# A change to a kernel

A Trainium2 kernel in Tile. Each change is traced through the code before it is run; then its result is given, and at the end why.

## The inputs

The reference program's inputs, by name, type and shape:

~~~text
x: float32 [32, 8, 256, 256]
L0_conv_K_local: float32 [8, 1, 3, 3]
L0_conv_Wp: float32 [128, 8, 3, 3]
L0_conv_bp: float32 [128]
L0_conv_Wu: float32 [8, 128, 1, 1]
L0_conv_bu: float32 [8]
L0_conv_Wg1: float32 [8, 24, 3, 3]
L0_conv_bg1: float32 [8]
L0_conv_Wg2: float32 [8, 8, 1, 1]
L0_conv_bg2: float32 [8]
L1_conv_weight: float32 [8, 8, 3, 3]
L1_conv_bias: float32 [8]
L2_conv_weight: float32 [8, 8, 3, 3]
L2_conv_bias: float32 [8]
L3_conv_weight: float32 [1, 1, 5, 5]
~~~

## The kernel

This version passes the check below.

~~~python
from contextlib import ExitStack
import numpy as np
import concourse.bass as bass
import concourse.tile as tile
from concourse import mybir
from concourse._compat import with_exitstack
F32 = mybir.dt.float32
BF16 = mybir.dt.bfloat16
AF = mybir.ActivationFunctionType
ALU = mybir.AluOpType
AX = mybir.AxisListType
PSUM = bass.MemoryType.PSUM
DRAM = bass.MemoryType.DRAM
P = 128
C = 8
H = W = 256
HB = 16
RB = H // HB
HP, WP = H + 2, W + 2
NPX = RB * W
NCH = NPX // 512
PW = 8
TY, TX = H // RB, W // PW
SY = TY + 1
SN = (TX + 2) * SY + 1
AT = SY + 1
RN = TX * SY - 1
RINGS = (
    (0, 16, PW - 1, PW, -SY, 1, 0),
    (16, 16, 0, PW, SY, 1, 0),
    (32, 8, (RB - 1) * PW, 1, -1 - SY, 3, SY),
    (56, 8, 0, 1, 1 - SY, 3, SY),
)
RING = 80
CP = 6
HALF = CP // 2
RQ = 4
BLOCK = 7.4
STEPS = 15
R_, EPS_, BETA_ = 3.9, 0.3, 0.15
FLOOR = -1.0e12
ROUND = 12582912.0
MAX_Q = 127.0
def window(ap, offset, dims):
    return bass.AP(ap.tensor, ap.offset + offset, [list(d) for d in dims])
@with_exitstack
def kernel_body(
    ctx, tc, x, patch, ring, taps, pick, wp, bp, wu, bu, wg1, wga, wgb, bg1, wg2, bg2, w1, b1, w2, b2, w3,
    w3h, eye, gavg, gavr, gsel, out,
):
    nc = tc.nc
    B = x.shape[0]
    keep = ctx.enter_context(tc.tile_pool(name="keep", bufs=1))
    dram = ctx.enter_context(tc.tile_pool(name="dram", bufs=1, space=DRAM))
    small = ctx.enter_context(tc.tile_pool(name="small", bufs=4))
    def const(pool, src, shape, name):
        t = pool.tile(shape, F32, name=name)
        nc.sync.dma_start(t, src)
        return t
    gavg_sb = const(keep, gavg, [P, P], "gavg_sb")
    gavr_sb = const(keep, gavr, [P, P], "gavr_sb")
    gsel_sb = const(keep, gsel, [P, 4], "gsel_sb")
    eye_sb = const(keep, eye, [P, P], "eye_sb")
    ones = keep.tile([P, P], F32, name="ones")
    nc.vector.memset(ones, 1.0)
    stat1 = keep.tile([P, B, 2], F32, name="stat1")
    peak1 = keep.tile([P, B], F32, name="peak1")
    x1_d = [dram.tile([P, NPX], F32, name=f"x1_d{b}") for b in range(B)]
    x3_d = [dram.tile([P, NPX], F32, name=f"x3_d{b}") for b in range(2)]
    def stats_parts(pool, bn, dst, avg, tag):
        mv = small.tile([P, 2], F32, name="mv")
        t = small.tile([P, 4], F32, name="t")
        u = small.tile([P, 4], F32, name="u")
        nc.vector.bn_aggr(mv, bn.rearrange("p a b -> p (a b)"))
        yield
        ps = pool.tile([P, 512], F32, name="ps", tag=tag)
        nc.tensor.matmul(ps[:, 0:1], avg, mv[:, 0:1], start=True, stop=True)
        nc.vector.tensor_copy(dst[:, 0:1], ps[:, 0:1])
        nc.vector.tensor_tensor(t[:, 0:1], mv[:, 0:1], dst[:, 0:1], ALU.subtract)
        nc.vector.tensor_tensor(t[:, 1:2], t[:, 0:1], t[:, 0:1], ALU.mult)
        nc.vector.tensor_tensor(t[:, 1:2], t[:, 1:2], mv[:, 1:2], ALU.add)
        yield
        ps2 = pool.tile([P, 512], F32, name="ps2", tag=tag)
        nc.tensor.matmul(ps2[:, 0:1], avg, t[:, 1:2], start=True, stop=True)
        nc.vector.tensor_scalar(u[:, 0:1], ps2[:, 0:1], 1e-5, None, ALU.add)
        yield
        nc.scalar.activation(u[:, 1:2], u[:, 0:1], AF.Sqrt)
        yield
        nc.vector.reciprocal(u[:, 2:3], u[:, 1:2])
        nc.vector.tensor_tensor(u[:, 2:3], u[:, 2:3], u[:, 0:1], ALU.mult)
        nc.vector.tensor_tensor(u[:, 3:4], u[:, 2:3], u[:, 1:2], ALU.add)
        nc.vector.tensor_scalar(u[:, 3:4], u[:, 3:4], 0.5, None, ALU.mult)
        nc.vector.reciprocal(dst[:, 1:2], u[:, 3:4])
    def group_stats(psum, bn, dst, avg):
        for _ in stats_parts(psum, bn, dst, avg, "ps"):
            pass
    def by_group(psum, st):
        sel = small.tile([P, 4, 2], F32, name="sel")
        for j in range(2):
            nc.vector.tensor_scalar(sel[:, :, j], gsel_sb, st[:, j : j + 1], None, ALU.mult)
        ps = psum.tile([P, 512], F32, name="ps")
        nc.tensor.matmul(ps[:, 0:8], ones, sel.rearrange("p a b -> p (a b)"), start=True, stop=True)
        got = small.tile([P, 4, 2], F32, name="got")
        nc.vector.tensor_copy(got.rearrange("p a b -> p (a b)"), ps[:, 0:8])
        return got
    def beside(queue, t, src, q):
        row, long = HB * WP, (HB - 1) * WP - 2
        for i, (p, to, at) in enumerate(((P - C, 1, 0), (0, 0, 1))):
            queue.dma_start(
                t[q + 24 * i : q + 24 * i + 24, :, :].rearrange("p k w -> p (k w)")[
                    :, to * WP : to * WP + long
                ],
                window(src, p * row + at * WP, [[row, C], [1, 3], [1, long]]),
            )
    def top(psum, t, name):
        m = small.tile([P, 1], F32, name=f"m_{name}")
        nc.vector.tensor_reduce(m, t, AX.X, ALU.max, apply_absolute_value=True)
        ps = psum.tile([P, 512], F32, name="ps")
        nc.tensor.matmul(ps[0:1, 0:P], m, eye_sb, start=True, stop=True)
        g = small.tile([1, 1], F32, name=f"g_{name}")
        nc.vector.tensor_reduce(g, ps[0:1, 0:P], AX.X, ALU.max)
        ps2 = psum.tile([P, 512], F32, name="ps2", tag="ps")
        nc.tensor.matmul(ps2[:, 0:1], ones[0:1, :], g, start=True, stop=True)
        got = keep.tile([P, 1], F32, name=f"top_{name}")
        nc.vector.tensor_copy(got, ps2[:, 0:1])
        return got
    with ExitStack() as es:
        wt = es.enter_context(tc.tile_pool(name="wt0", bufs=1))
        imp = es.enter_context(tc.tile_pool(name="im", bufs=2))
        qp = es.enter_context(tc.tile_pool(name="quarters", bufs=2))
        hp = es.enter_context(tc.tile_pool(name="h", bufs=3))
        ps_c = es.enter_context(tc.tile_pool(name="ps_c", bufs=3, space=PSUM))
        ps_n = es.enter_context(tc.tile_pool(name="ps_n", bufs=2, space=PSUM))
        psum = es.enter_context(tc.tile_pool(name="ps_a", bufs=3, space=PSUM))
        patch_sb = const(wt, patch, [P, CP, P], "patch_sb")
        ring_sb = const(wt, ring, [RING, CP, P], "ring_sb")
        taps_sb = const(wt, taps, [P, 9], "taps_sb")
        pick_sb = const(wt, pick, [P, P], "pick_sb")
        wp_sb = const(wt, wp, [72, P], "wp_sb")
        bp_sb = const(wt, bp, [P, 1], "bp_sb")
        wu_sb = const(wt, wu, [P, 4, 32], "wu_sb")
        bu_sb = const(wt, bu, [P, 1], "bu_sb")
        wg1_sb = const(wt, wg1, [P, 3, 3, P], "wg1_sb")
        wga_sb = const(wt, wga, [96, P], "wga_sb")
        wgb_sb = const(wt, wgb, [72, P], "wgb_sb")
        bg1_sb = const(wt, bg1, [P, 1], "bg1_sb")
        wg2_sb = const(wt, wg2, [P, P], "wg2_sb")
        bg2_sb = const(wt, bg2, [P, 1], "bg2_sb")
        for t in (patch_sb, ring_sb):
            flat = t.rearrange("p c m -> p (c m)")
            nc.vector.tensor_scalar(flat, flat, -R_ * (1.0 - BETA_) * EPS_, None, ALU.mult)
        nc.vector.tensor_scalar(taps_sb, taps_sb, -R_ * (1.0 - BETA_) * EPS_, None, ALU.mult)
        nc.vector.tensor_scalar(
            taps_sb[:, 4:5], taps_sb[:, 4:5], -R_ * (1.0 - BETA_) * (1.0 - EPS_), None, ALU.add
        )
        for c in range(CP):
            nc.vector.scalar_tensor_tensor(
                patch_sb[:, c, :], eye_sb, -R_ * (1.0 - BETA_) * (1.0 - EPS_), patch_sb[:, c, :],
                ALU.mult, ALU.add,
            )
        xbs = [wt.tile([P, RB, WP], F32, name=f"xb{i}") for i in range(2)]
        d2s = [wt.tile([P, RQ, W], F32, name=f"d2_{i}") for i in range(2)]
        nh = wt.tile([P, 8, WP], F32, name="nh")
        zero = wt.tile([C, WP], F32, name="zero")
        hbs = [wt.tile([72, 2, WP], F32, name=f"hb{i}") for i in range(2)]
        states = [wt.tile([P, HALF, SN], F32, name=f"state{i}") for i in range(2)]
        rings = [wt.tile([RING, HALF, SN], F32, name=f"rings{i}") for i in range(2)]
        flat = wt.tile([P, NPX], F32, name="flat")
        acc = wt.tile([P, RQ, W], F32, name="acc")
        sts = [[wt.tile([P, 2], F32, name=f"st{j}_{i}") for j in range(2)] for i in range(2)]
        strip = wt.tile([P, RQ + 2, WP], F32, name="strip")
        for t in (*xbs, nh, zero, *hbs, *states, *rings, strip):
            nc.gpsimd.memset(t, 0.0)
        xn_d = [dram.tile([C, HP, WP], F32, name=f"xn_d{i}") for i in range(3)]
        nr_d = [dram.tile([P, HB, WP], F32, name=f"nr_d{i}") for i in range(3)]
        cr_d = [dram.tile([P, HB, WP], F32, name=f"cr_d{i}") for i in range(3)]
        for t in xn_d:
            nc.sync.dma_start(
                window(t, 0, [[HP * WP, C], [(HP - 1) * WP, 2], [1, WP]]),
                nh[0:C, 0:2, :],
            )
        def inner(c):
            return states[c // HALF][:, c % HALF, AT : AT + TX * SY].rearrange("p (x y) -> p x y", y=SY)[:, :, 0:TY]
        def spread(half):
            long = (HALF - 1) * SN + RN
            state = states[half]
            row = state.ap[0][0]
            to = rings[half].rearrange("p c n -> p (c n)")
            for q, n, p, step, far, m, by in RINGS:
                at = p * row + AT + far
                dims = [[step * row, n]] + ([[by, m]] if m > 1 else []) + [[1, long]]
                nc.sync.dma_start(to[q : q + n * m, 0:long], window(state, at, dims))
        def edges():
            nc.sync.dma_start(strip[2:P, 0, 1 : 1 + W], strip[0 : P - 2, RQ, 1 : 1 + W])
            nc.sync.dma_start(strip[0 : P - 2, RQ + 1, 1 : 1 + W], strip[2:P, 1, 1 : 1 + W])
        def errands(b):
            four = [slice(r, r + 4) for r in range(0, RB, 4)]
            if b >= 0:
                xb = xbs[b % 2]
                for r in four:
                    nc.gpsimd.dma_start(
                        window(
                            xn_d[b % 3], (1 + r.start) * WP,
                            [[HP * WP, C], [RB * WP, HB], [1, 4 * WP]],
                        ),
                        xb[:, r, :].rearrange("p r w -> p (r w)"),
                    )
                    yield
            if b + 1 < B:
                xb, d2 = xbs[(b + 1) % 2], d2s[(b + 1) % 2]
                rows = x[b + 1].rearrange("c (k r) w -> (c k) r w", k=HB)
                for r in four:
                    nc.gpsimd.dma_start(xb[:, r, 1 : 1 + W], rows[:, r, :])
                    yield
                nc.gpsimd.dma_start(
                    d2.rearrange("p r w -> p (r w)"),
                    window(
                        x, ((b + 1) * C + CP) * H * W, [[RQ * W, H // RQ], [H * W, 2], [1, RQ * W]]
                    ),
                )
                yield
            if b >= 0:
                for r in four:
                    nc.gpsimd.dma_start(
                        window(
                            nr_d[b % 3], r.start // 4 * C * HB * WP,
                            [[WP, P], [4 * C * HB * WP, 4], [1, WP]],
                        ),
                        xbs[b % 2][:, r, :],
                    )
                    yield
            if b + 1 == B:
                return
            bn = small.tile([P, RB, 6], F32, name="bn0")
            for r in range(0, RB, 2):
                nc.vector.bn_stats(bn[:, r, :], xb[:, r, 1 : 1 + W])
                nc.vector.bn_stats(bn[:, r + 1, :], xb[:, r + 1, 1 : 1 + W])
                yield
            st, st2 = sts[(b + 1) % 2]
            for _ in stats_parts(ps_c, bn, st, gavg_sb, "psc"):
                yield
            yield
            ps = ps_c.tile([P, 512], F32, name="ps", tag="psc")
            nc.tensor.matmul(ps[:, 0:2], pick_sb, st, start=True, stop=True)
            nc.vector.tensor_copy(st2, ps[:, 0:2])
        def lattice(b, ahead):
            xb, d2 = xbs[b % 2], d2s[b % 2]
            st, st2 = sts[b % 2]
            xi = xb[:, :, 1 : 1 + W]
            own = strip[:, 1 : 1 + RQ, 1 : 1 + W]
            def tap(dy, dx):
                nc.vector.scalar_tensor_tensor(
                    acc, strip[:, dy : dy + RQ, dx : dx + W],
                    taps_sb[:, 3 * dy + dx : 3 * dy + dx + 1],
                    d2 if dy == 1 and dx == 0 else acc, ALU.mult, ALU.add,
                )
            nc.vector.tensor_scalar(
                flat.rearrange("p (x r w) -> p r x w", x=TX, r=RB),
                xi.rearrange("p r (x w) -> p r x w", w=PW),
                st[:, 0:1], st[:, 1:2], ALU.subtract, ALU.mult,
            )
            yield 5
            for t4 in range(TX // 4):
                ps = psum.tile([P, 512], F32, name="ps")
                for j in range(4):
                    nc.tensor.transpose(
                        ps[:, bass.ts(j, P)], flat[:, bass.ts(4 * t4 + j, P)], eye_sb
                    )
                nc.scalar.copy(flat[:, bass.ts(t4, 512)], ps)
                if t4 == 0:
                    nc.vector.tensor_scalar(
                        xi, xi, st[:, 0:1], st[:, 1:2], ALU.subtract, ALU.mult
                    )
                if t4 == 1:
                    nc.vector.tensor_scalar(
                        d2, d2, st2[:, 0:1], st2[:, 1:2], ALU.subtract, ALU.mult
                    )
                    nc.vector.scalar_tensor_tensor(own, d2, 1.0, d2, ALU.subtract, ALU.mult)
                    edges()
                yield 1
            dr = flat.rearrange("p (x c y) -> p c x y", x=TX, c=C)
            for c in range(CP):
                nc.vector.scalar_tensor_tensor(
                    inner(c), dr[:, c], 1.0, dr[:, c], ALU.subtract, ALU.mult
                )
                nc.scalar.mul(dr[:, c], dr[:, c], BETA_)
                if c == 0:
                    nc.scalar.mul(d2, d2, BETA_)
                if c % HALF == HALF - 1:
                    spread(c // HALF)
                yield 1.5
            yield 4
            for step in range(STEPS):
                for half in range(2):
                    mine = range(HALF * half, HALF * half + HALF)
                    pss = []
                    for c in mine:
                        ps = ps_c.tile([P, 512], F32, name="psc")
                        pss.append(ps.rearrange("p (x y) -> p x y", y=TY))
                        nc.tensor.matmul(pss[-1], patch_sb[:, c, :], inner(c), start=True, stop=False)
                    for c in mine:
                        nc.tensor.matmul(
                            pss[c % HALF], ring_sb[:, c, :],
                            rings[half][:, c % HALF, 0 : TX * SY].rearrange(
                                "p (x y) -> p x y", y=SY
                            )[:, :, 0:TY],
                            start=False, stop=True,
                        )
                    for c in mine:
                        nc.vector.scalar_tensor_tensor(
                            inner(c), pss[c % HALF], FLOOR, dr[:, c], ALU.max, ALU.add
                        )
                    for c in mine:
                        v = inner(c)
                        if step < STEPS - 1:
                            nc.vector.scalar_tensor_tensor(v, v, 1.0, v, ALU.subtract, ALU.mult)
                        else:
                            nc.vector.tensor_scalar(
                                dr[:, c], v, 0.0001, 1.0 - 0.0001, ALU.max, ALU.min
                            )
                    if step < STEPS - 1:
                        spread(half)
                    for dy in (1,) if half == 0 else (0, 2):
                        for dx in range(3):
                            tap(dy, dx)
                    if half == 1 and step < STEPS - 1:
                        nc.vector.tensor_scalar(acc, acc, FLOOR, None, ALU.max)
                        nc.vector.scalar_tensor_tensor(own, acc, 1.0, acc, ALU.subtract, ALU.mult)
                        edges()
                    if half == 1 and step == STEPS - 1:
                        nc.vector.tensor_scalar(own, acc, 0.0001, 1.0 - 0.0001, ALU.max, ALU.min)
                    next(ahead, None)
                    yield BLOCK
            for t4 in range(TX // 4):
                ps = psum.tile([P, 512], F32, name="ps")
                for j in range(4):
                    nc.tensor.transpose(
                        ps[:, bass.ts(j, P)], flat[:, bass.ts(4 * t4 + j, P)], eye_sb
                    )
                nc.vector.tensor_copy(
                    xb[0 : HB * CP, :, 1 + 32 * t4 : 33 + 32 * t4].rearrange(
                        "p r (x w) -> p r x w", w=PW
                    ),
                    ps[0 : HB * CP].rearrange("p (x r w) -> p r x w", x=4, r=RB),
                )
                yield 1
            for r in range(0, RB, 4):
                nc.gpsimd.dma_start(
                    window(
                        cr_d[b % 3], r // 4 * C * HB * WP,
                        [[WP, HB * CP], [4 * C * HB * WP, 4], [1, WP]],
                    ),
                    xb[0 : HB * CP, r : r + 4, :],
                )
            row = HB * WP
            for q in range(HB // RQ):
                for c in range(2):
                    at = (C * q + CP + c) * row
                    nc.sync.dma_start(
                        window(cr_d[b % 3], at, [[WP, HB], [4 * C * row, RQ], [1, WP]]),
                        window(
                            strip, (2 * q + c) * (RQ + 2) * WP + WP,
                            [[8 * (RQ + 2) * WP, HB], [WP, RQ], [1, WP]],
                        ),
                    )
        def beside_blocks(t, src, q, k0, n, slots):
            row = src.shape[1] * WP
            for i, (p, k) in enumerate(((P - C, k0 - 1), (0, k0 + 1))):
                to = t[q + 24 * i : q + 24 * i + 24, :, :].rearrange("p k w -> p (k w)")
                runs = []
                for j in range(n):
                    at = slots[k + j] if 0 <= k + j < HB else None
                    if runs and at is not None and runs[-1][2] is not None and at == runs[-1][2] + runs[-1][1]:
                        runs[-1][1] += 1
                    else:
                        runs.append([j, 1, at])
                for j, m, at in runs:
                    long = m * WP - 2
                    source, row_, start = (zero, WP, 0) if at is None else (src, row, p * row + at * WP)
                    nc.gpsimd.dma_start(
                        to[:, j * WP : j * WP + long],
                        window(source, start, [[row_, C], [1, 3], [1, long]]),
                    )
        place = [0]
        def gated():
            run = 8 * WP - 2
            SLOTS = [k % 8 for k in range(HB)]
            due = {}
            ims, sums = [], {}
            def load(n, half):
                b, r2 = divmod(n, NCH)
                im = imp.tile([72, 2, 8 * WP], F32, name="im")
                ims.append(im)
                for dy in range(3):
                    for k in range(2):
                        at = ((2 * r2 + k) * RB + 8 * half + dy) * WP
                        nc.gpsimd.dma_start(
                            im[24 * dy : 24 * dy + 24, k, 0:run],
                            window(xn_d[b % 3], at, [[HP * WP, C], [1, 3], [1, run]]),
                        )
                        yield
            def gate(n, quarter):
                b, r2 = divmod(n, NCH)
                k0 = 2 * r2
                if r2 % 2 == 0:
                    for name, t in (("xq", nr_d), ("cq", cr_d)):
                        quarter[name] = qp.tile([P, 4, WP], F32, name=name)
                        nc.gpsimd.dma_start(quarter[name], t[b % 3][:, k0 : k0 + 4, :])
                    quarter["ha"] = qp.tile([96, 4, WP], F32, name="ha")
                    for q, t in ((0, nr_d), (48, cr_d)):
                        beside_blocks(quarter["ha"], t[b % 3], q, k0, 4, range(HB))
                xc = hp.tile([P, 2, W], F32, name="xc", bufs=2)
                for k in range(2):
                    for j in range(4):
                        at = b * C * H * W + ((k0 + k) * RB + j) * W
                        nc.gpsimd.dma_start(
                            xc[32 * j : 32 * j + 32, k, :],
                            window(x, at, [[4 * W, 4], [H * W, C], [1, W]]),
                        )
                yield 0
                xq, cq, ha = (
                    quarter[i][:, 2 * (r2 % 2) : 2 * (r2 % 2) + 2, :] for i in ("xq", "cq", "ha")
                )
                pg = ps_n.tile([P, 512], F32, name="pg", tag="pn")
                o = pg.rearrange("p (k w) -> p k w", w=W)
                for s, src in enumerate((xq, cq, nh[:, k0 % 8 : k0 % 8 + 2, :])):
                    for dx in range(3):
                        nc.tensor.matmul(
                            o, wg1_sb[:, s, dx, :], src[:, :, dx : dx + W],
                            start=s == dx == 0, stop=False,
                        )
                    yield 2.6
                nc.tensor.matmul(o, wga_sb, ha[:, :, 0:W], start=False, stop=False)
                nc.tensor.matmul(o, wgb_sb, hbs[r2 % 2][:, :, 0:W], start=False, stop=True)
                g1 = hp.tile([P, 512], F32, name="g1", tag="gt", bufs=2)
                nc.scalar.activation(g1, pg, AF.Relu, bias=bg1_sb)
                yield 1.7
                pq = psum.tile([P, 512], F32, name="pq", tag="ps")
                nc.tensor.matmul(pq, wg2_sb, g1, start=True, stop=True)
                gt = hp.tile([P, 2, W], F32, name="gt", tag="gt", bufs=2)
                nc.scalar.activation(gt.rearrange("p r w -> p (r w)"), pq, AF.Sigmoid, bias=bg2_sb)
                yield 0.9
                if r2 == 0:
                    sums[b] = (
                        small.tile([P, NCH, 6], F32, name="bn"),
                        small.tile([P, 2, NCH], F32, name="ext"),
                    )
                bn, ext = sums[b]
                ci = cq[:, :, 1 : 1 + W]
                ni = nh[:, k0 % 8 : k0 % 8 + 2, 1 : 1 + W]
                df = hp.tile([P, 2, W], F32, name="df", bufs=1)
                nc.vector.tensor_tensor(df, ci, ni, ALU.subtract)
                nc.vector.tensor_tensor(gt, gt, df, ALU.mult)
                nc.vector.tensor_tensor(gt, gt, ni, ALU.add)
                nc.vector.tensor_tensor(xc, xc, gt, ALU.add)
                flat = xc.rearrange("p k w -> p (k w)")
                nc.vector.bn_stats(bn[:, r2, :], flat)
                nc.vector.tensor_reduce(ext[:, 0, r2 : r2 + 1], flat, AX.X, ALU.max)
                nc.vector.tensor_reduce(ext[:, 1, r2 : r2 + 1], flat, AX.X, ALU.min)
                nc.gpsimd.dma_start(x1_d[b][:, bass.ts(r2, 512)], flat)
                yield 0
                if r2 < NCH - 1:
                    return
                st = stat1[:, b, :]
                for _ in stats_parts(ps_c, bn, st, gavr_sb, "psc"):
                    yield 0
                ext2 = small.tile([P, 2], F32, name="ext2")
                nc.vector.tensor_reduce(ext2[:, 0:1], ext[:, 0, :], AX.X, ALU.max)
                nc.vector.tensor_reduce(ext2[:, 1:2], ext[:, 1, :], AX.X, ALU.min)
                nc.vector.tensor_scalar(ext2, ext2, st[:, 0:1], st[:, 1:2], ALU.subtract, ALU.mult)
                nc.vector.tensor_reduce(
                    peak1[:, b : b + 1], ext2, AX.X, ALU.max, apply_absolute_value=True
                )
                yield 0
            def close(n, pn):
                r2 = n % NCH
                nc.scalar.activation(
                    nh[:, 2 * r2 % 8 : 2 * r2 % 8 + 2, 1 : 1 + W],
                    pn.rearrange("p (k w) -> p k w", w=W), AF.Sigmoid, bias=bu_sb,
                )
                if r2 > 0:
                    beside_blocks(hbs[(r2 - 1) % 2], nh, 0, 2 * r2 - 2, 2, SLOTS)
                if r2 == NCH - 1:
                    beside_blocks(hbs[r2 % 2], nh, 0, 2 * r2, 2, SLOTS)
            def pieces(batch):
                for g in due.pop(batch, ()):
                    w = next(g, None)
                    if w is not None:
                        due.setdefault(batch + 1, []).append(g)
                        yield w
            late = []
            def second():
                n, pn, four = late.pop()
                for hh, r in four:
                    i, q = divmod(r, 4)
                    nc.tensor.matmul(
                        pn[32 * q : 32 * q + 32, :], wu_sb[:, i, :], hh,
                        start=i == 0, stop=i == 3,
                    )
                if four[-1][1] == RB - 1:
                    close(n, pn)
            batch, quarter = 0, None
            for half in range(2):
                for _ in load(0, half):
                    pass
            coming = iter(())
            for n in range(B * NCH):
                place[0] = n
                if n % 2 == 0:
                    quarter = {}
                due.setdefault(batch + 6, []).append(gate(n, quarter))
                for half in range(2):
                    im = ims.pop(0)
                    for rows in ((0, 1, 2, 3), (4, 5, 6, 7)):
                        four = []
                        for i, j in enumerate(rows):
                            ph = psum.tile([P, 512], F32, name="ph", tag="ps")
                            nc.tensor.matmul(
                                ph.rearrange("p (k w) -> p k w", w=W), wp_sb,
                                im[:, :, j * WP : j * WP + W], start=True, stop=True,
                            )
                            hh = hp.tile([P, 512], F32, name="hh", bufs=6)
                            nc.scalar.activation(hh, ph, AF.Relu, bias=bp_sb)
                            four.append((hh, 8 * half + j))
                            next(coming, None)
                            if i % 2 == 0:
                                next(coming, None)
                            if i == 1 and late:
                                second()
                                yield 1.9
                            yield 0.87
                        if half == 0 and rows[0] == 0:
                            pn = ps_n.tile([P, 512], F32, name="pn")
                        late.append((n, pn, four))
                        yield from pieces(batch)
                        batch += 1
                    coming = load(n + 1, half) if n + 1 < B * NCH else iter(())
            second()
            yield 1.9
            while due:
                yield from pieces(batch)
                batch += 1
        with tc.manual_schedule():
            rest, left = gated(), 0.0
            for _ in errands(-1):
                pass
            for b in range(B):
                ahead = errands(b)
                for gap in lattice(b, ahead):
                    if b > 0:
                        left += gap
                        while left > 0 and place[0] < b * NCH:
                            left -= next(rest)
                        left = min(left, 0.0)
                for _ in ahead:
                    pass
            for _ in rest:
                pass
    with ExitStack() as es:
        wt = es.enter_context(tc.tile_pool(name="wt1", bufs=1))
        two = es.enter_context(tc.tile_pool(name="two", bufs=2))
        psum = es.enter_context(tc.tile_pool(name="ps_b", bufs=3, space=PSUM))
        ps_v = es.enter_context(tc.tile_pool(name="ps_v", bufs=5, space=PSUM))
        w1_sb = const(wt, w1, [P, 4, P], "w1_sb")
        b1_sb = const(wt, b1, [P, 1], "b1_sb")
        w2_sb = const(wt, w2, [P, 4, P], "w2_sb")
        b2_sb = const(wt, b2, [P, 1], "b2_sb")
        w3_sb = const(wt, w3, [P, 5, P], "w3_sb")
        w3h_sb = const(wt, w3h, [72, 2, P], "w3h_sb")
        w1f = w1_sb.rearrange("p a b -> p (a b)")
        sc = wt.tile([P, 4], F32, name="sc")
        for j, m in ((0, top(psum, peak1, "x")), (1, top(psum, w1f, "w"))):
            nc.vector.reciprocal(sc[:, j : j + 1], m)
            nc.vector.tensor_scalar(sc[:, j : j + 1], sc[:, j : j + 1], MAX_Q, None, ALU.mult)
        nc.vector.tensor_tensor(sc[:, 2:3], sc[:, 0:1], sc[:, 1:2], ALU.mult)
        nc.vector.reciprocal(sc[:, 3:4], sc[:, 2:3])
        def quantize(dst, t, s):
            nc.vector.tensor_scalar(t, t, s, MAX_Q, ALU.mult, ALU.min)
            nc.vector.tensor_scalar(t, t, -MAX_Q, ROUND, ALU.max, ALU.add)
            nc.scalar.activation(dst, t, AF.Copy, bias=-ROUND)
        w1_bf = wt.tile([P, 4, P], BF16, name="w1_bf")
        quantize(w1_bf.rearrange("p a b -> p (a b)"), w1f, sc[:, 1:2])
        qh = wt.tile([P, HB, WP], BF16, name="qh")
        qb = wt.tile([72, HB, WP], BF16, name="qb")
        xh = wt.tile([P, HB, WP], F32, name="xh")
        xb2 = wt.tile([72, HB, WP], F32, name="xb2")
        xr = wt.tile([P, 2, C, W + 4], F32, name="xr")
        xr2 = wt.tile([72, C, W + 4], F32, name="xr2")
        for t in (qh, qb, xh, xb2, xr, xr2):
            nc.gpsimd.memset(t, 0.0)
        def conv3(src, near, w, i):
            ps = ps_v.tile([P, 512], F32, name="psv")
            o = ps.rearrange("p (k w) -> p k w", w=W)
            for dx in range(3):
                nc.tensor.matmul(
                    o, w[:, dx, :], src[:, 2 * i : 2 * i + 2, dx : dx + W],
                    start=dx == 0, stop=False,
                )
            nc.tensor.matmul(
                o, w[0:72, 3, :], near[:, 2 * i : 2 * i + 2, 0:W], start=False, stop=True
            )
            return ps
        def layer1(b):
            x1 = two.tile([P, NPX], F32, name="x1")
            nc.gpsimd.dma_start(x1, x1_d[b])
            for k in range(4):
                t = two.tile([P, 1024], F32, name="tq")
                nc.vector.tensor_scalar(
                    t, x1[:, bass.ts(k, 1024)], stat1[:, b, 0:1], stat1[:, b, 1:2],
                    ALU.subtract, ALU.mult,
                )
                quantize(
                    qh[:, 4 * k : 4 * k + 4, 1 : 1 + W],
                    t.rearrange("p (r w) -> p r w", w=W), sc[:, 0:1],
                )
            beside(nc.sync, qb, qh, 0)
            x2 = two.tile([P, NPX], F32, name="x2")
            bn = small.tile([P, NCH, 6], F32, name="bn")
            for i in range(NCH):
                ps = conv3(qh, qb, w1_bf, i)
                c = x2[:, bass.ts(i, 512)]
                nc.scalar.activation(c, ps, AF.Identity, bias=b1_sb, scale=sc[:, 3:4])
                nc.vector.tensor_tensor(c, c, x1[:, bass.ts(i, 512)], ALU.add)
                nc.vector.bn_stats(bn[:, i, :], c)
            st = small.tile([P, 2], F32, name="st2")
            group_stats(psum, bn, st, gavr_sb)
            return x2, st
        def layer2(b, x2, st):
            nc.vector.tensor_scalar(
                xh[:, :, 1 : 1 + W], x2.rearrange("p (k w) -> p k w", w=W),
                st[:, 0:1], st[:, 1:2], ALU.subtract, ALU.mult,
            )
            beside(nc.sync, xb2, xh, 0)
            bn = small.tile([P, NCH, 6], F32, name="bn")
            for i in range(NCH):
                ps = conv3(xh, xb2, w2_sb, i)
                c = x2[:, bass.ts(i, 512)]
                nc.vector.scalar_tensor_tensor(c, ps, b2_sb, c, ALU.add, ALU.add)
                nc.vector.bn_stats(bn[:, i, :], c)
            x3 = x3_d[b % 2]
            nc.gpsimd.dma_start(x3, x2)
            st3 = small.tile([P, 2], F32, name="st3")
            group_stats(psum, bn, st3, gavr_sb)
            gs = by_group(psum, st3)
            y = two.tile([P, 2, C, W], F32, name="y")
            for k in range(HB):
                for i in range(4):
                    m = RB * (k % 8) + 4 * i
                    nc.gpsimd.dma_start(
                        y[m : m + 4, k // 8, :, :],
                        window(x3, i * C * NPX + k * W, [[4 * C * NPX, 4], [NPX, C], [1, W]]),
                    )
            return y, gs
        def layer3(b, y, gs):
            for g in range(4):
                for k in range(2):
                    nc.vector.tensor_scalar(
                        xr[:, k, 2 * g : 2 * g + 2, 2 : 2 + W], y[:, k, 2 * g : 2 * g + 2, :],
                        gs[:, g, 0:1], gs[:, g, 1:2], ALU.subtract, ALU.mult,
                    )
            wide = C * (W + 4)
            for k, p, other in ((0, 0, 1), (1, P - 2, 0)):
                nc.sync.dma_start(
                    xr2[10 * k : 10 * k + 10].rearrange("p c w -> p (c w)")[:, 0 : wide - 4],
                    window(xr, (2 * p + other) * wide, [[2 * wide, 2], [1, 5], [1, wide - 4]]),
                )
            for g in range(4):
                for k in range(2):
                    ps = ps_v.tile([P, 512], F32, name="psv")
                    o = ps.rearrange("p (c w) -> p c w", w=W)
                    for dx in range(5):
                        nc.tensor.matmul(
                            o, w3_sb[:, dx, :], xr[:, k, 2 * g : 2 * g + 2, dx : dx + W],
                            start=dx == 0, stop=False,
                        )
                    nc.tensor.matmul(
                        o, w3h_sb[:, k, :], xr2[:, 2 * g : 2 * g + 2, 0:W],
                        start=False, stop=True,
                    )
                    c = y[:, k, 2 * g : 2 * g + 2, :]
                    nc.vector.tensor_tensor(c, o, c, ALU.add)
            for k in range(2):
                nc.sync.dma_start(
                    out[b, :, k * P : (k + 1) * P, :].rearrange("c p w -> p c w"), y[:, k, :, :]
                )
        twos, threes = {}, {}
        for b in range(B + 3):
            if b >= 3:
                layer3(b - 3, *threes.pop(b - 3))
            if 1 <= b <= B:
                threes[b - 1] = layer2(b - 1, *twos.pop(b - 1))
            if b < B:
                twos[b] = layer1(b)
def laid_out(inputs):
    f = np.float32
    K = inputs["L0_conv_K_local"]
    rows = np.arange(P)
    w3 = np.zeros((P, 5, P), f)
    w3h = np.zeros((72, 2, P), f)
    k5 = inputs["L3_conv_weight"][0, 0]
    patch = np.zeros((P, CP, P), f)
    ring = np.zeros((RING, CP, P), f)
    for m in rows:
        for dy in range(3):
            for dx in range(3):
                y, x = m // PW + dy - 1, m % PW + dx - 1
                far = (-SY if x < 0 else SY if x >= PW else 0) + (-1 if y < 0 else y >= RB)
                p = y % RB * PW + x % PW
                if far == 0:
                    patch[p, :, m] = K[:CP, 0, dy, dx]
                for q, n, p0, step, far0, count, by in RINGS:
                    for j in range(count):
                        i, off = divmod(p - p0, step)
                        if far0 + j * by == far and off == 0 and 0 <= i < n:
                            ring[q + i * count + j, :, m] = K[:CP, 0, dy, dx]
    for dy in range(5):
        for m in rows:
            k = m + dy - 2
            if k < 0:
                w3h[10 + 5 * (k + 2) : 15 + 5 * (k + 2), 1, m] = k5[dy]
            elif k >= P:
                w3h[5 * (k - P) : 5 * (k - P) + 5, 0, m] = k5[dy]
            else:
                w3[k, :, m] = k5[dy]
    def on_rows(w):
        o, i = w.shape[:2]
        a = np.zeros((RB, i, 3, RB, o), f)
        for r in range(RB):
            for dy in range(3):
                if 0 <= r + dy - 1 < RB:
                    a[r + dy - 1, :, :, r, :] = w[:, :, dy, :].transpose(1, 2, 0)
        turn = np.arange(RB) % 4 * 4 + np.arange(RB) // 4
        return a[turn][:, :, :, turn].reshape(RB * i, 3, RB * o)
    def beside(w):
        o, i = w.shape[:2]
        a = np.zeros((2, i, 3, RB, o), f)
        a[0, :, :, 0, :] = w[:, :, 0, :].transpose(1, 2, 0)
        a[1, :, :, RB - 1, :] = w[:, :, 2, :].transpose(1, 2, 0)
        return a.reshape(6 * i, RB * o)
    def whole(w):
        a = np.zeros((P, 4, P), f)
        a[:, 0:3] = on_rows(w)
        a[0 : 6 * w.shape[1], 3] = beside(w)
        return a
    def per_row(v):
        return np.tile(v, RB)[:, None]
    Wg1 = inputs["L0_conv_Wg1"]
    parts = [Wg1[:, C * s : C * s + C] for s in range(3)]
    wgb = np.zeros((72, P), f)
    wgb[0:48] = beside(parts[2])
    wu = np.zeros((P, 4, 4, C), f)
    for r in range(4):
        wu[:, r, r] = inputs["L0_conv_Wu"][:, :, 0, 0].T
    wg2 = np.zeros((RB, C, RB, C), f)
    for r in range(RB):
        wg2[r, :, r, :] = inputs["L0_conv_Wg2"][:, :, 0, 0].T
    pair = np.arange(P) % C // 2
    gavr = (pair[:, None] == pair).astype(f) / f(32)
    gavg = np.zeros((P, P), f)
    gsel = np.zeros((P, 4), f)
    for g in range(4):
        gavg[32 * g : 32 * g + 32, 32 * g : 32 * g + 32] = 1 / 32
        gsel[2 * g, g] = 1
    arrays = dict(
        x=inputs["x"],
        patch=patch,
        ring=ring,
        taps=np.tile(K[CP:, 0].reshape(2, 9), (P // 2, 1)),
        pick=np.repeat((np.arange(P) == HB * CP)[:, None], P, 1).astype(f),
        wp=inputs["L0_conv_Wp"].transpose(2, 1, 3, 0).reshape(72, P),
        bp=inputs["L0_conv_bp"][:, None],
        wu=wu.reshape(P, 4, 4 * C),
        bu=per_row(inputs["L0_conv_bu"]),
        wg1=np.stack([on_rows(w) for w in parts], 1),
        wga=np.concatenate([beside(w) for w in parts[:2]]),
        wgb=wgb,
        bg1=per_row(inputs["L0_conv_bg1"]),
        wg2=wg2.reshape(P, P),
        bg2=per_row(inputs["L0_conv_bg2"]),
        w1=whole(inputs["L1_conv_weight"]),
        b1=per_row(inputs["L1_conv_bias"]),
        w2=whole(inputs["L2_conv_weight"]),
        b2=per_row(inputs["L2_conv_bias"]),
        w3=w3,
        w3h=w3h,
        eye=np.eye(P, dtype=f),
        gavg=gavg,
        gavr=gavr,
        gsel=gsel,
    )
    return {k: np.ascontiguousarray(v) for k, v in arrays.items()}
def program(arrays):
    import concourse.bacc as bacc
    nc = bacc.Bacc("TRN2", target_bir_lowering=False, num_devices=1)
    args = {
        name: nc.dram_tensor(f"in_{name}", a.shape, F32, kind="ExternalInput").ap()
        for name, a in arrays.items()
    }
    out = nc.dram_tensor("out", arrays["x"].shape, F32, kind="ExternalOutput").ap()
    with tile.TileContext(nc) as tc:
        kernel_body(tc, **args, out=out)
    return nc
def kernel(**inputs):
    from concourse.bass_utils import run_bass_kernel_spmd
    arrays = laid_out({k: np.asarray(v) for k, v in inputs.items()})
    nc = program(arrays)
    r = run_bass_kernel_spmd(nc, [{f"in_{k}": a for k, a in arrays.items()}], core_ids=[0])
    return r.results[0]["out"]
~~~

## The check

Each version is built for the chip and then run in the instruction-level simulator with its race detector on. The run must end, and the outputs must be finite and agree with the reference within bounds. A version can fail by a data race, a semaphore race, a deadlock, NaN or inf, wrong values, a read of memory that it has not written, or a refusal by the build. The simulator fills memory that was never written with NaN and refuses most reads of bytes that still belong to an earlier tile. Tile gives a tile its slot at its first write; tiles of one tag take their slots in the order in which the code first writes them, while other ready work may be reordered; a deadlock over slots is found when the kernel is built.

## Change 1, to the kernel above

~~~diff
--- before.py
+++ after.py
@@ -35,7 +35,7 @@
 CP = 6
 HALF = CP // 2
 RQ = 4
-BLOCK = 7.4
+BLOCK = 6.5
 STEPS = 15
 R_, EPS_, BETA_ = 3.9, 0.3, 0.15
 FLOOR = -1.0e12
@@ -45,7 +45,7 @@
     return bass.AP(ap.tensor, ap.offset + offset, [list(d) for d in dims])
 @with_exitstack
 def kernel_body(
-    ctx, tc, x, patch, ring, taps, pick, wp, bp, wu, bu, wg1, wga, wgb, bg1, wg2, bg2, w1, b1, w2, b2, w3,
+    ctx, tc, x, patch, ring, taps, kern, pick, wp, bp, wu, bu, wg1, wga, wgb, bg1, wg2, bg2, w1, b1, w2, b2, w3,
     w3h, eye, gavg, gavr, gsel, out,
 ):
     nc = tc.nc
@@ -66,7 +66,7 @@
     stat1 = keep.tile([P, B, 2], F32, name="stat1")
     peak1 = keep.tile([P, B], F32, name="peak1")
     x1_d = [dram.tile([P, NPX], F32, name=f"x1_d{b}") for b in range(B)]
-    x3_d = [dram.tile([P, NPX], F32, name=f"x3_d{b}") for b in range(2)]
+    x3_d = [dram.tile([C, H, W], F32, name=f"x3_d{b}") for b in range(2)]
     def stats_parts(pool, bn, dst, avg, tag):
         mv = small.tile([P, 2], F32, name="mv")
         t = small.tile([P, 4], F32, name="t")
@@ -135,6 +135,7 @@
         patch_sb = const(wt, patch, [P, CP, P], "patch_sb")
         ring_sb = const(wt, ring, [RING, CP, P], "ring_sb")
         taps_sb = const(wt, taps, [P, 9], "taps_sb")
+        kern_sb = const(wt, kern, [P, CP, 9], "kern_sb")
         pick_sb = const(wt, pick, [P, P], "pick_sb")
         wp_sb = const(wt, wp, [72, P], "wp_sb")
         bp_sb = const(wt, bp, [P, 1], "bp_sb")
@@ -153,6 +154,14 @@
         nc.vector.tensor_scalar(
             taps_sb[:, 4:5], taps_sb[:, 4:5], -R_ * (1.0 - BETA_) * (1.0 - EPS_), None, ALU.add
         )
+        lift = wt.tile([P, CP], F32, name="lift")
+        nc.vector.tensor_reduce(lift, kern_sb, AX.X, ALU.add)
+        nc.vector.tensor_scalar(
+            lift, lift, 0.25 * R_ * (1.0 - BETA_) * EPS_, 0.25 * R_ * (1.0 - BETA_) * (1.0 - EPS_),
+            ALU.mult, ALU.add,
+        )
+        minus = wt.tile([P, 1], F32, name="minus")
+        nc.vector.memset(minus, -0.5)
         for c in range(CP):
             nc.vector.scalar_tensor_tensor(
                 patch_sb[:, c, :], eye_sb, -R_ * (1.0 - BETA_) * (1.0 - EPS_), patch_sb[:, c, :],
@@ -169,9 +178,12 @@
         acc = wt.tile([P, RQ, W], F32, name="acc")
         sts = [[wt.tile([P, 2], F32, name=f"st{j}_{i}") for j in range(2)] for i in range(2)]
         strip = wt.tile([P, RQ + 2, WP], F32, name="strip")
-        for t in (*xbs, nh, zero, *hbs, *states, *rings, strip):
+        for t in (*xbs, nh, zero, *hbs, strip):
             nc.gpsimd.memset(t, 0.0)
+        for t in (*states, *rings):
+            nc.gpsimd.memset(t, 0.25)
         xn_d = [dram.tile([C, HP, WP], F32, name=f"xn_d{i}") for i in range(3)]
+        xr_d = [dram.tile([P, HB, W], F32, name=f"xr_d{i}") for i in range(3)]
         nr_d = [dram.tile([P, HB, WP], F32, name=f"nr_d{i}") for i in range(3)]
         cr_d = [dram.tile([P, HB, WP], F32, name=f"cr_d{i}") for i in range(3)]
         for t in xn_d:
@@ -235,6 +247,14 @@
             for r in range(0, RB, 2):
                 nc.vector.bn_stats(bn[:, r, :], xb[:, r, 1 : 1 + W])
                 nc.vector.bn_stats(bn[:, r + 1, :], xb[:, r + 1, 1 : 1 + W])
+                if r < 8:
+                    nc.gpsimd.dma_start(
+                        window(
+                            xr_d[(b + 1) % 3], r // 2 * C * HB * W,
+                            [[W, P], [4 * C * HB * W, 4], [1, W]],
+                        ),
+                        xb[:, 2 * r : 2 * r + 4, 1 : 1 + W],
+                    )
                 yield
             st, st2 = sts[(b + 1) % 2]
             for _ in stats_parts(ps_c, bn, st, gavg_sb, "psc"):
@@ -280,10 +300,10 @@
                 yield 1
             dr = flat.rearrange("p (x c y) -> p c x y", x=TX, c=C)
             for c in range(CP):
-                nc.vector.scalar_tensor_tensor(
-                    inner(c), dr[:, c], 1.0, dr[:, c], ALU.subtract, ALU.mult
-                )
-                nc.scalar.mul(dr[:, c], dr[:, c], BETA_)
+                nc.scalar.activation(inner(c), dr[:, c], AF.Square, bias=minus)
+                nc.scalar.activation(
+                    dr[:, c], dr[:, c], AF.Identity, bias=lift[:, c : c + 1], scale=BETA_
+                )
                 if c == 0:
                     nc.scalar.mul(d2, d2, BETA_)
                 if c % HALF == HALF - 1:
@@ -307,19 +327,13 @@
                             start=False, stop=True,
                         )
                     for c in mine:
-                        nc.vector.scalar_tensor_tensor(
-                            inner(c), pss[c % HALF], FLOOR, dr[:, c], ALU.max, ALU.add
-                        )
-                    for c in mine:
-                        v = inner(c)
-                        if step < STEPS - 1:
-                            nc.vector.scalar_tensor_tensor(v, v, 1.0, v, ALU.subtract, ALU.mult)
-                        else:
+                        ps = pss[c % HALF]
+                        nc.vector.scalar_tensor_tensor(ps, ps, FLOOR, dr[:, c], ALU.max, ALU.add)
+                    if step == STEPS - 1:
+                        for c in mine:
                             nc.vector.tensor_scalar(
-                                dr[:, c], v, 0.0001, 1.0 - 0.0001, ALU.max, ALU.min
+                                dr[:, c], pss[c % HALF], 0.0001, 1.0 - 0.0001, ALU.max, ALU.min
                             )
-                    if step < STEPS - 1:
-                        spread(half)
                     for dy in (1,) if half == 0 else (0, 2):
                         for dx in range(3):
                             tap(dy, dx)
@@ -330,7 +344,12 @@
                     if half == 1 and step == STEPS - 1:
                         nc.vector.tensor_scalar(own, acc, 0.0001, 1.0 - 0.0001, ALU.max, ALU.min)
                     next(ahead, None)
-                    yield BLOCK
+                    yield 1.7
+                    if step < STEPS - 1:
+                        for c in mine:
+                            nc.scalar.activation(inner(c), pss[c % HALF], AF.Square, bias=minus)
+                        spread(half)
+                    yield BLOCK - 1.7
             for t4 in range(TX // 4):
                 ps = psum.tile([P, 512], F32, name="ps")
                 for j in range(4):
@@ -410,13 +429,7 @@
                     for q, t in ((0, nr_d), (48, cr_d)):
                         beside_blocks(quarter["ha"], t[b % 3], q, k0, 4, range(HB))
                 xc = hp.tile([P, 2, W], F32, name="xc", bufs=2)
-                for k in range(2):
-                    for j in range(4):
-                        at = b * C * H * W + ((k0 + k) * RB + j) * W
-                        nc.gpsimd.dma_start(
-                            xc[32 * j : 32 * j + 32, k, :],
-                            window(x, at, [[4 * W, 4], [H * W, C], [1, W]]),
-                        )
+                nc.gpsimd.dma_start(xc, xr_d[b % 3][:, k0 : k0 + 2, :])
                 yield 0
                 xq, cq, ha = (
                     quarter[i][:, 2 * (r2 % 2) : 2 * (r2 % 2) + 2, :] for i in ("xq", "cq", "ha")
@@ -527,7 +540,7 @@
                                 next(coming, None)
                             if i == 1 and late:
                                 second()
-                                yield 1.9
+                                yield 1.05
                             yield 0.87
                         if half == 0 and rows[0] == 0:
                             pn = ps_n.tile([P, 512], F32, name="pn")
@@ -536,7 +549,7 @@
                         batch += 1
                     coming = load(n + 1, half) if n + 1 < B * NCH else iter(())
             second()
-            yield 1.9
+            yield 1.05
             while due:
                 yield from pieces(batch)
                 batch += 1
@@ -638,18 +651,20 @@
                 nc.vector.scalar_tensor_tensor(c, ps, b2_sb, c, ALU.add, ALU.add)
                 nc.vector.bn_stats(bn[:, i, :], c)
             x3 = x3_d[b % 2]
-            nc.gpsimd.dma_start(x3, x2)
+            for r in range(RB):
+                m = r % 4 * 4 + r // 4
+                nc.gpsimd.dma_start(
+                    window(x3, r * W, [[H * W, C], [RB * W, HB], [1, W]]),
+                    x2[C * m : C * m + C, :].rearrange("p (k w) -> p k w", w=W),
+                )
             st3 = small.tile([P, 2], F32, name="st3")
             group_stats(psum, bn, st3, gavr_sb)
             gs = by_group(psum, st3)
             y = two.tile([P, 2, C, W], F32, name="y")
-            for k in range(HB):
-                for i in range(4):
-                    m = RB * (k % 8) + 4 * i
-                    nc.gpsimd.dma_start(
-                        y[m : m + 4, k // 8, :, :],
-                        window(x3, i * C * NPX + k * W, [[4 * C * NPX, 4], [NPX, C], [1, W]]),
-                    )
+            for k in range(2):
+                nc.gpsimd.dma_start(
+                    y[:, k, :, :], window(x3, k * P * W, [[W, P], [H * W, C], [1, W]])
+                )
             return y, gs
         def layer3(b, y, gs):
             for g in range(4):
@@ -766,6 +781,7 @@
         patch=patch,
         ring=ring,
         taps=np.tile(K[CP:, 0].reshape(2, 9), (P // 2, 1)),
+        kern=np.tile(K[:CP, 0].reshape(1, CP, 9), (P, 1, 1)),
         pick=np.repeat((np.arange(P) == HB * CP)[:, None], P, 1).astype(f),
         wp=inputs["L0_conv_Wp"].transpose(2, 1, 3, 0).reshape(72, P),
         bp=inputs["L0_conv_bp"][:, None],
~~~

### Trace

1. The hunks, in order.
 - `BLOCK` goes 7.4 to 6.5, and `second()` yields 1.05 instead of 1.9: interleave weights only.
 - New input `kern`, with SBUF tiles `kern_sb`, `lift`, `minus` in `wt0`.
 - `x3_d` becomes `[C, H, W]`; its store becomes 16 DMAs and its load into `y` two.
 - `states` and `rings` are memset to 0.25.
 - New DRAM tiles `xr_d` (three) are written in `errands` and read into `xc` in `gate`.
 - The lattice state becomes an ACT `Square` with bias -0.5; `dr` gains `lift`.
 - The step result stays in PSUM (`ps_c`, tag "psc", 3 slots). The `Square` that reads it moves past `next(ahead, None)` and past a new `yield 1.7`.

2. Algebra. The old state was v(v-1) = (v-0.5)² - 0.25; the new one is 0.25 larger. The nine weights of one channel sum to -R(1-β)(ε·ΣK + 1-ε). The excess in PSUM is 0.25 times that, so 0.25·R(1-β)(ε·ΣK + 1-ε) must be added back. `lift` is ΣK·0.25·R(1-β)ε + 0.25·R(1-β)(1-ε), the same number. It enters through `bias=lift[:, c : c + 1], scale=BETA_`, once per image.

3. Does every out-of-image tap see 0.25? `states` starts at 0.25, and `inner` writes only TY of SY = 17 cells per column, so separators and outer columns keep 0.25. `spread` copies those too. The largest ring column read is 31·17+15 = 542 = RN-1, inside the copied run. Closed. The strip channels keep their old form and zero borders.

4. Operands. `scalar_tensor_tensor(ps, ps, FLOOR, dr[:, c], ...)` has one PSUM input, an SBUF input and an fp32 PSUM output. The Trainium skill's PSUM page allows 4-byte VectorE writes there and at most one PSUM tensor input. The next group's patch matmul uses `start=True`, which overwrites, so the DVE data left in the bank does not matter. `tensor_reduce(lift, kern_sb, AX.X, ...)` maps [128,6,9] to [128,6]. `minus` is memset before use.

5. `xr_d` layout. For r = 0, 2, 4, 6 the source is rows 2r to 2r+3. In units of W the target is (r//2)·128 + (16c+k) + 512j. Divided by HB = 16, the partition is 32j + 8(r//2) + c and the column is k. The old `xc` put row 4i+j, channel c, at 32j+8i+c. They agree, with i = r//2. The data is still raw: `xb` is normalised only in the next lattice.

6. `xr_d` reuse. Image b's buffer is overwritten in `errands(b+2)`, at calls 14 to 17 (4+4+1+4 = 13 yields come before). The last gate of image b starts 6 batches after its n, about 1.5 n into image b+1. One n costs 16·0.87 + 4·1.05 + 10.4 = 28.5. Lattice b+2 has offered about 5+8+9+4+13·6.5 = 110 by then, nearly four n. The reads are traced before the overwrite. Closed. One image costs about 228 and a lattice offers about 229, so the new weights balance.

7. `x3_d`. The store puts partition group m = r%4·4 + r//4 at image rows 16k+r. The load `window(x3, k * P * W, [[W, P], [H * W, C], [1, W]])` reads row 128k+p into `y[p, k]`. The old load put row 16k+4i+a at partition 16(k%8)+4i+a. Same placement.

8. Space. `wt0`: tiles 109128 + weights 13876 + new 244 = 123248. `im` 33024, `quarters` 24768, `h` 22528: 203568. `keep` about 2064+12B, `small` about 3136: 208768+12B, against about 212992. Padding of small tiles to 32 bytes adds about 1.3 KB; growth is about 0.3 KB. No refusal follows unless B is large.

9. PSUM slots of "psc". Each half writes three tiles, `pss[0..2]`, filling all 3 slots. Formerly the last read, `scalar_tensor_tensor(inner(c), pss[...])`, came before `next(ahead, None)`. Now `nc.scalar.activation(inner(c), pss[c % HALF], AF.Square, bias=minus)` comes after it. Does anything between ask for "psc"? `errands` does: `stats_parts(ps_c, bn, st, gavg_sb, "psc")` and the final pick matmul.

10. Counting calls of `ahead` for b ≥ 0 and b+1 < B: 13 yields of DMA, 8 of `bn_stats`; call 22 does `bn_aggr`; call 23 writes the first stats `ps`; call 24 writes `ps2`; call 25 takes the root; call 26 does the reciprocals and yields; call 27 writes the pick `ps`. Calls 23 and 24 are step 11, halves 0 and 1; call 27 is step 13, half 0. All have `step < STEPS - 1`, so all three `pss` are still held. Step 14 reads its tiles earlier and is harmless.

11. So at call 23 the fourth "psc" tile is first written while the three slots are released only by `Square`s later in the code. Taken as one strict program order, this stops at b = 0. If only each engine's order is kept, b = 0 escapes: PE waits at the stats matmul, while ACT reaches `Square`, which needs only earlier DVE work.

12. With b ≥ 1, `yield 1.7` lets `rest` run before `Square` is emitted. It emits `nc.tensor.matmul(ph..., wp_sb, ...)` and `nc.scalar.activation(hh, ph, AF.Relu, ...)`. In engine order PE holds: stats matmul, then `ph`. ACT holds: Relu on `ph`, then `Square`. Stats matmul waits for a slot from `Square`; `Square` sits behind Relu; Relu waits for `ph`; `ph` sits behind the stats matmul. That is a cycle. `left` lies between -2.6 and 0 before 1.7 is added, so not every window runs `rest`, but there are three windows per image plus the gate's own `stats_parts` on the same tag.

13. Can reordering open it? Other ready work may be reordered: `ph` and its Relu do not depend on the stats matmul, and a free scheduler could run them and `Square` first. The block is inside `tc.manual_schedule()`, whose weights `BLOCK`, 0.87 and 1.05 hand-place work, which suggests the written order is kept. Its definition is not printed, so this remains the uncertain point. Other tags close: the `pn` tag holds at most one `pn` and one `pg`, and the `ps` tiles are consumed where they are written.

14. Weighing. Values, layouts, `xr_d` reuse and operands hold. The one fault is the extended life of `pss` across `next(ahead, None)` and the new yield, with a fourth tile requested from three slots. Under kept order it is a slot deadlock, found at build; under free reordering the version would run correctly. The forecast is a deadlock, with real doubt left by step 13.

Verdict before the run: it deadlocks (chance of passing: 37 in 100).

### Result

The version deadlocked.

~~~text
DeadlockException: Deadlock detected!
Tile ps_2725 (needed by I-2726, InstMatmult from kernel.py::77) is waiting for a slot of tag 'psc' of pool 'ps_c' (bufs=3); all of that tag's slots are held by psc_2710, psc_2712, psc_2714.
Tile im_2813 (needed by I-2814, InstDMACopy from kernel.py::416) is waiting for a slot of tag 'im' (without tag= or offset=, a tile's tag is its name) of pool 'im' (bufs=2); all of that tag's slots are held by im_2568, im_2692.
If the tiles on a line above must be live at the same time, raise bufs= for their tag or give some of them another tag.
  line 822, in kernel: nc = program(arrays)
  line 816, in program: with tile.TileContext(nc) as tc:
~~~

## Trying a fix

Steps 10 to 12 found this: `ps_2725`, the mean matmul's tile in `stats_parts`, asks for a fourth "psc" slot while `psc_2710`, `psc_2712` and `psc_2714` await their late `Square`s. The waiting `im_2813` likely only follows. All three borrowers, `gate`'s included, need slots outside `ps_c`.

~~~diff
--- before.py
+++ after.py
@@ -258,8 +258,8 @@
                 yield
             st, st2 = sts[(b + 1) % 2]
-            for _ in stats_parts(ps_c, bn, st, gavg_sb, "psc"):
+            for _ in stats_parts(psum, bn, st, gavg_sb, "ps"):
                 yield
             yield
-            ps = ps_c.tile([P, 512], F32, name="ps", tag="psc")
+            ps = psum.tile([P, 512], F32, name="ps", tag="ps")
             nc.tensor.matmul(ps[:, 0:2], pick_sb, st, start=True, stop=True)
             nc.vector.tensor_copy(st2, ps[:, 0:2])
@@ -476,5 +476,5 @@
                     return
                 st = stat1[:, b, :]
-                for _ in stats_parts(ps_c, bn, st, gavr_sb, "psc"):
+                for _ in stats_parts(psum, bn, st, gavr_sb, "ps"):
                     yield 0
                 ext2 = small.tile([P, 2], F32, name="ext2")
~~~

Only the lattice's `psc` tiles remain in `ps_c`, and each half's three are read before the next half asks. Every "ps" tile, the moved ones included, has its reader written before the next yield, so its three slots free in written order. PSUM stays at 3 + 2 + 3 = 8 banks. The remaining risk is a hidden fault: rounding of the 0.25-shifted state over 15 steps, or the reuse of `xr_d`; both look sound by the trace. Chance of passing: 88 in 100.

The patched version passed the check.

The run confirms that the three moved requests end the deadlock and that the values hold; the patched version was not run on a chip. It cures the fault and keeps all of change 1, but statistics now share three "ps" slots with transposes, `ph` and `pq`. "both look sound by the trace" is false of rounding: step 2 checks only algebra. Putting the `Square`s back before `next(ahead, None)` would also mend it, giving up their delay. Neither that variant nor `gate`'s hunk alone was run.

## Why change 1 failed

Tile gives a tile its slot at its first write, and tiles of one tag are first written in the order of the code; the check's own text says so. A fourth tile therefore cannot be written until a holder is released, and a release queued behind that write never comes. Before the change, the last PSUM read of each half stood before `next(ahead, None)` and before the yield, so no resumed code asked for a slot whose releasing read was still to be written.

On a chip. The build stops while the instructions are being ordered, so no program exists and nothing reaches a chip.

The trace in hindsight. The forecast was right, and steps 9, 10 and 12 decided it. Step 6 has one false number: the last gate of image b starts "about 1.5 n into image b+1". The gate booked with `due.setdefault(batch + 6, [])` starts after the third of four row groups of the next n, so about 0.75 n in; the slack is larger and the close stands. Step 13 rested on the unprinted meaning of `manual_schedule`; the result settles that reordering did not open the cycle. The message names `im_2568` and `im_2692`, both numbered before `ps_2725`, so `gated` had already run and the reported stop is at b ≥ 1, matching the engine-order branch of step 11. The gate's own use of the tag, named in step 12, is moved to "ps" in the patched version.

To carry over. When a change moves the last read of a pool tile past a generator call or yield, list every tile of the same tag that the resumed code can first write there. Add those that live at once to the tiles still held, and compare the sum with `bufs`. Where it is larger, look for instructions emitted there that sit ahead of the releasing read on its engine and wait, directly or through others, on the blocked write.
